# A change to a kernel

A Trainium2 kernel in Tile. Each change is traced through the code before it is run; then its result is given, and at the end why.

## The inputs

From the reference program:

~~~python
kernel_name = 'mk_gnn_ffn_d1_gnn_r8_071fa7'
~~~

The reference program's inputs, by name, type and shape:

~~~text
x: float32 [6250, 256]
src: int32 [100000]
dst: int32 [100000]
edge_attr_96: float32 [100000, 96]
L0_gnn_u: float32 [8, 64]
L0_gnn_W1: float32 [608, 1024]
L0_gnn_b1: float32 [1024]
L0_gnn_W2: float32 [1024, 256]
L0_gnn_b2: float32 [256]
L0_ffn_gate_w: float32 [256, 16]
L0_ffn_gate_b: float32 [16]
L0_ffn_w1: float32 [16, 256, 512]
L0_ffn_b1: float32 [16, 512]
L0_ffn_w2: float32 [16, 512, 256]
L0_ffn_b2: float32 [16, 256]
L0_ffn_gamma: float32 [256]
L0_ffn_beta: float32 [256]
~~~

## The kernel

This version passes the check below. Parts that the changes do not touch are left out, as marked.

~~~python
from contextlib import ExitStack
import concourse.bass as bass
import concourse.tile as tile
from concourse import mybir
from concourse.bass import IndirectOffsetOnAxis, ds
from concourse.masks import make_identity
from concourse._compat import with_exitstack
F32 = mybir.dt.float32
BF16 = mybir.dt.bfloat16
I32 = mybir.dt.int32
U32 = mybir.dt.uint32
AF = mybir.ActivationFunctionType
OP = mybir.AluOpType
AX = mybir.AxisListType
PSUM = bass.MemoryType.PSUM
DRAM = bass.MemoryType.DRAM
# ... lines 17 to 24 stand in the diff
FS = 5
SB = 256
NA = 14
# ... lines 28 to 34 stand in the diff
def kernel_body(
    ctx: ExitStack,
    tc: tile.TileContext,
    x: bass.AP,
    dst: bass.AP,
    edge: bass.AP,
    u: bass.AP,
    w1: bass.AP,
    b1: bass.AP,
# ... lines 44 to 52 left out
):
    nc = tc.nc
    N, D = x.shape
    E, EF = edge.shape
    GF = u.shape[1]
    HID = w1.shape[1]
    NE = gate_w.shape[1]
    NT = N // P
    EJ = E // P
    EP = P * RR
    DC = D // 128
    HC = HID // 128
    FF = 512
    FC = FF // 128
    W2O = DC * FF
    B1O = W2O + FC * D
    WROW = B1O + FC
# ... lines 70 to 83 stand in the diff
    y_d = dram.tile([2 * N, D], F32, name="y_d")
    def halves(o, i):
        return [(o[a:z], i[a:z]) for a, z in ((0, PA), (PA, P))]
    const = ctx.enter_context(tc.tile_pool(name="const", bufs=1))
    row_i = const.tile([128, 128], F32, name="row_i")
    nc.gpsimd.iota(row_i, pattern=[[1, 128]], base=0, channel_multiplier=0,
                   allow_small_or_imprecise_dtypes=True)
    part_i = const.tile([128, 1], F32, name="part_i")
    nc.gpsimd.iota(part_i, pattern=[[0, 1]], base=0, channel_multiplier=1,
                   allow_small_or_imprecise_dtypes=True)
    ident = const.tile([128, 128], F32, name="ident")
# ... lines 95 to 105 left out
    before = const.tile([128, 128], F32, name="before")
    eps_t = const.tile([P, 1], F32, name="eps_t")
    nc.vector.memset(eps_t, EPS)
    meta = ctx.enter_context(tc.tile_pool(name="meta", bufs=1))
    ne_n = meta.tile([P, NT], F32, name="ne_n")
    rc_n = meta.tile([P, NT], F32, name="rc_n")
# ... lines 112 to 115 left out
    cnt_f = meta.tile([P, NT], F32, name="cnt_f")
# ... lines 117 to 119 left out
    wgt = ctx.enter_context(tc.tile_pool(name="wgt", bufs=1))
    w1x = wgt.tile([128, DC, HID], F32, name="w1x")
    w1a = wgt.tile([EF, 3, HID], F32, name="w1a")
    w2s = wgt.tile([128, HC, D], F32, name="w2s")
    b1c = wgt.tile([128, HC], F32, name="b1c")
    c1 = wgt.tile([128, HC], F32, name="c1")
    u0 = wgt.tile([GF, 1], F32, name="u0")
    gws = wgt.tile([128, DC, NE], F32, name="gws")
    gbs = wgt.tile([P, NE], F32, name="gbs")
    b2b = wgt.tile([P, D], F32, name="b2b")
    fill = wgt.tile([128, DR], F32, name="fill")
# ... lines 131 to 135 left out
    rawp = edges.enter_context(tc.tile_pool(name="raw", bufs=2, side="right"))
# ... lines 137 to 142 left out
    def load_edges(i):
        c, s, n = chunks[i]
        e0, J = REG[c]
        raw = rawp.tile([P, RR, JS, EF], F32, name="raw")
        src = edge[e0:e0 + EP * J].rearrange("(p r j) f -> p r j f", p=P, j=J)
        for o, i_ in halves(raw[:, :, :n], src[:, :, s:s + n]):
            nc.sync.dma_start(o.rearrange("p r j f -> p r (j f)"), i_.rearrange("p r j f -> p r (j f)"))
        raws[i] = raw
    rwp = edges.enter_context(tc.tile_pool(name="rw", bufs=2, side="right"))
    ix = edges.enter_context(tc.tile_pool(name="ix", bufs=1, side="right"))
    chp = edges.enter_context(tc.tile_pool(name="ch", bufs=1, side="right"))
    banks = ctx.enter_context(ExitStack())
    eps = banks.enter_context(tc.tile_pool(name="eps", bufs=1, space=PSUM))
    mlp = ExitStack()
    ld = mlp.enter_context(tc.tile_pool(name="ld", bufs=2))
    ga = mlp.enter_context(tc.tile_pool(name="ga", bufs=4))
    wk = mlp.enter_context(tc.tile_pool(name="wk", bufs=2))
    htp = mlp.enter_context(tc.tile_pool(name="ht", bufs=HC + 1))
    gtp = mlp.enter_context(tc.tile_pool(name="gt", bufs=2))
    sm = mlp.enter_context(tc.tile_pool(name="sm", bufs=2))
    xrp = mlp.enter_context(tc.tile_pool(name="xr", bufs=1))
    pTp = banks.enter_context(tc.tile_pool(name="pT", bufs=2, space=PSUM))
    pHp = banks.enter_context(tc.tile_pool(name="pH", bufs=2, space=PSUM))
    pOp = banks.enter_context(tc.tile_pool(name="pO", bufs=2, space=PSUM))
# ... lines 167 to 194 stand in the diff
        k3, b3 = (t[c].rearrange("p r j -> p (r j)") for t in (keep, bar))
        nc.vector.tensor_tensor(k3, di[:, 0:L], di[:, 1:L + 1], op=OP.is_equal)
        nc.vector.tensor_scalar(b3, k3, 2.0, -1.0, op0=OP.mult, op1=OP.add)
# ... lines 198 to 228 stand in the diff
            rw = rwp.tile([P, RR, JS, 2 * EF], F32, name="rw")
            bcast = [P, RR, EF]
            for j in reversed(range(n)):
                x_j, su, mx = raw[:, :, j, :], rw[:, :, j, 0:EF], rw[:, :, j, EF:]
                if prev is None:
                    nc.scalar.copy(su, x_j)
                    nc.scalar.copy(mx, x_j)
                    prev = x_j, x_j
                else:
                    nc.vector.tensor_tensor(su, prev[0], keep[c][:, :, s + j, None].to_broadcast(bcast), op=OP.mult)
                    nc.vector.tensor_tensor(mx, prev[1], bar[c][:, :, s + j, None].to_broadcast(bcast), op=OP.min)
                    yield 1.9, False, None
                    nc.vector.tensor_tensor(su, su, x_j, op=OP.add)
                    nc.vector.tensor_tensor(mx, mx, x_j, op=OP.max)
                    prev = su, mx
# ... lines 244 to 261 stand in the diff
    def for_pe(fn):
        deferred.append((clock[0], fn))
    def tell_pe(now=False):
        while deferred and (now or deferred[0][0] < clock[0]):
            deferred.pop(0)[1]()
            told[0] = -1 if now else clock[0]
    def edge_stream():
        parts, of = [], 0
        def next_part():
            for cost in parts.pop(0)():
                yield cost
            stored[of] = not parts
        def ready():
            return not deferred and (clock[0] < 0 or told[0] < clock[0])
        for cost, whole, end in steps():
            yield cost
            if whole and parts and ready():
                yield from next_part()
            if end is not None:
                while parts:
                    tell_pe(True)
# ... lines 283 to 292 stand in the diff
            yield from next_part()
    chain = [None]
    def chain_runs(c):
        prev = prevs.pop(c)
        ct = chp.tile([P, RR, 2 * EF], F32, name="ct")
        kb, kp, kb2 = (chp.tile([P, RR], F32, name=nm) for nm in ("kbar", "kp", "kbar2"))
        def over_runs():
            nc.vector.tensor_scalar(kb, kall[:, c], 2.0, -1.0, op0=OP.mult, op1=OP.add)
            nc.vector.tensor_scalar(kb, kb, BIG, None, op0=OP.mult)
# ... lines 302 to 307 left out
            for r in reversed(range(RR - 1)):
                to = ct[:, r, 0:EF], ct[:, r, EF:]
# ... lines 310 to 316 left out
            over_runs.pk = pk = eps.tile([EF, 3, P], F32, name="ps")
# ... lines 318 to 339 left out
            over_runs.pc = pc = eps.tile([P, 2 * EF], F32, name="ps")
            for h in range(2):
                nc.tensor.transpose(pc[:, h * EF:(h + 1) * EF], chain[0][:, h, 1:], ident[:EF, :EF])
        def to_runs():
            tmp = chp.tile([P, RR, EF], F32, name="tmp")
            for h, k, o0, o1 in ((0, kp, OP.mult, OP.add), (1, kb2, OP.min, OP.max)):
                cs = ct[:, :, h * EF:(h + 1) * EF]
                nc.vector.tensor_tensor(tmp, over_runs.pc[:, None, h * EF:(h + 1) * EF].to_broadcast([P, RR, EF]),
                                        k[:, :, None].to_broadcast([P, RR, EF]), op=o0)
                nc.vector.tensor_tensor(cs, cs, tmp, op=o1)
                yield 1.9
            nc.gpsimd.dma_start(carry_d[EP * c:EP * (c + 1)].rearrange("(p r) f -> p r f", p=P), ct)
        return [over_runs, over_partitions, to_runs]
# ... lines 353 to 359 stand in the diff
        nc.vector.tensor_tensor(dsx, ident[:100, None, :100].to_broadcast([100, QB, 100]),
                                dsf[:, :, None].to_broadcast([100, QB, 100]), op=OP.mult)
        ps_b = eps.tile([P, NBK], F32, name="ps")
        nc.tensor.matmul(ps_b, ones[:100, :P], dsx.rearrange("p q k -> p (q k)"), start=True, stop=True)
        nc.scalar.copy(b1r, ps_b)
    nhalf = ix.tile([P, NT], F32, name="nhalf")
    acc1 = ix.tile([P, NT], F32, name="acc1")
    acc2 = ix.tile([P, NT], F32, name="acc2")
    blk_f = ix.tile([P, NT], F32, name="blk_f")
    blk_i = ix.tile([P, NT], I32, name="blk_i")
    rp = ix.tile([P, NT + 1], F32, name="rp")
# ... lines 371 to 378 left out
        nc.vector.tensor_scalar(before, row_i, part_i, None, op0=OP.is_gt)
# ... lines 380 to 382 left out
    def node_cols(b):
        g0 = sum(IB[:b])
        return GRP[g0 + IB[b] - 1][0], GRP[g0][1]
    def find_block(t):
        junk = ix.tile([P, NBK], BF16, name="junk")
        nc.scalar.activation(junk, b1r, AF.Sign, scale=-1.0, bias=nhalf[:, t:t + 1], accum_out=acc1[:, t:t + 1])
    def take_blocks(a, z):
        cols = slice(a, z)
        nc.vector.tensor_scalar(blk_f[:, cols], acc1[:, cols], float(NBK), 0.5, op0=OP.add, op1=OP.mult)
        nc.vector.tensor_scalar(blk_f[:, cols], blk_f[:, cols], -1.0, 0.0, op0=OP.add, op1=OP.max)
        nc.vector.tensor_copy(blk_i[:, cols], blk_f[:, cols])
        for t in reversed(range(a, z)):
            gbs_[t] = ix.tile([P, KB], I32, name="gb", bufs=4)
            nc.gpsimd.indirect_dma_start(out=gbs_[t], out_offset=None, in_=dst_b,
                                         in_offset=IndirectOffsetOnAxis(ap=blk_i[:, t:t + 1], axis=0))
    gbs_ = {}
    def find_edge(t):
        junk = ix.tile([P, NBK], BF16, name="junk")
        nc.scalar.activation(junk[:, :KB], gbs_.pop(t), AF.Sign, scale=-1.0, bias=nhalf[:, t:t + 1],
                             accum_out=acc2[:, t:t + 1])
    ends = {}
    def bounds(b):
        a, z = node_cols(b)
        n = z - a
        cols = slice(a, z)
        nc.vector.tensor_scalar(rp[:, cols], acc2[:, cols], float(KB), 0.5, op0=OP.add, op1=OP.mult)
        nc.vector.scalar_tensor_tensor(rp[:, cols], blk_f[:, cols], float(KB), rp[:, cols], op0=OP.mult, op1=OP.add)
        ends[b] = ps_e = pGp.tile([P, GS * NE], F32, name="pg")
        nc.tensor.matmul(ps_e[:, :n], sh, rp[:, cols], start=True, stop=False)
        nc.tensor.matmul(ps_e[:, :n], wrap, rp[:, a + 1:z + 1], start=False, stop=True)
    def counts(b):
        a, z = node_cols(b)
        cols = slice(a, z)
        cnt = ix.tile([P, NT], F32, name="cnt")[:, 0:z - a]
        nc.vector.tensor_sub(cnt, ends[b], rp[:, cols])
        nc.vector.scalar_tensor_tensor(cnt, cnt, nf, cnt_f[:, cols], op0=OP.mult, op1=OP.add)
# ... lines 419 to 424 stand in the diff
        cols = slice(a, z)
        c = region[sum(IB[:b + 1]) - 1]
        def tmp(name, dt=F32):
            return ix.tile([P, NT], dt, name=name)[:, 0:n]
        end = tmp("end")
        nc.vector.tensor_copy(end, ends[b][:, :n])
        ends[b] = end
        f, e0, J, q0, m = tmp("f"), tmp("e0"), tmp("J"), tmp("q0"), tmp("m")
        nc.vector.tensor_scalar(f, rp[:, cols], float(E - 1), None, op0=OP.min)
        nc.vector.memset(e0, float(REG[0][0]))
        nc.vector.memset(J, float(JR[0]))
        nc.vector.memset(q0, 0.0)
        for k in range(1, c + 1):
            nc.vector.tensor_scalar(m, f, float(REG[k - 1][0]), None, op0=OP.is_lt)
            for t, d in ((e0, REG[k][0] - REG[k - 1][0]), (J, JR[k] - JR[k - 1]), (q0, EP)):
                nc.vector.scalar_tensor_tensor(t, m, float(d), t, op0=OP.mult, op1=OP.add)
        q, q_i, rj = tmp("q"), tmp("q_i", I32), tmp("rj")
        nc.vector.reciprocal(rj, J)
        nc.vector.tensor_sub(q, f, e0)
        nc.vector.scalar_tensor_tensor(q, q, 0.5, rj, op0=OP.add, op1=OP.mult)
        nc.vector.tensor_scalar(q, q, -0.5, None, op0=OP.add)
        nc.vector.tensor_copy(q_i, q)
        nc.vector.tensor_copy(q, q_i)
        nc.vector.tensor_scalar(q, q, 1.0, None, op0=OP.add)
        nc.vector.tensor_mul(m, q, J)
        nc.vector.tensor_add(m, m, e0)
        nc.vector.scalar_tensor_tensor(cross[:, cols], end, nf, m, op0=OP.mult, op1=OP.is_gt)
        nc.vector.tensor_scalar(gate_m[:, cols], cross[:, cols], 2.0, -1.0, op0=OP.mult, op1=OP.add)
        nc.vector.tensor_scalar(gate_m[:, cols], gate_m[:, cols], BIG, None, op0=OP.mult)
        nc.vector.tensor_scalar(m, q, float(EP), -2.0 * EP, op0=OP.is_equal, op1=OP.mult)
        nc.vector.tensor_add(q, q, m)
        nc.vector.tensor_add(q, q, q0)
# ... lines 457 to 463 stand in the diff
    def take_x(g):
        a, z = GRP[g]
        xt = ld.tile([P, GS, D], F32, name="xt", bufs=3)
        nc.sync.dma_start(xt[:, :z - a], x[a * P:z * P].rearrange("(i p) d -> p i d", p=P))
        G[g]["xt"] = xt
    def stats_x(g, half):
        a, z = GRP[g]
        n, xt = z - a, G[g]["xt"]
        if half == 0:
            G[g]["mv"] = sm.tile([P, GS, 2], F32, name="mva")
        for i in range(n)[half * 2:half * 2 + 2]:
            bs = sm.tile([P, 6], F32, name="bsa")
            nc.vector.bn_stats(bs, xt[:, i, :])
            nc.vector.bn_aggr(G[g]["mv"][:, i, :], bs)
    def root_x(g):
        n = GRP[g][1] - GRP[g][0]
        G[g]["rs"] = rs = sm.tile([P, GS], F32, name="rsa")
        nc.scalar.activation(rs[:, :n], G[g]["mv"][:, :n, 1], AF.Sqrt, bias=eps_t)
# ... lines 482 to 494 left out
    def keep_x(g):
        n = GRP[g][1] - GRP[g][0]
        xt = G[g]["xt"]
        for i in range(n):
            nc.scalar.activation(xt[:, i, :], xt[:, i, :], AF.Identity, scale=G[g]["rs1"][:, i:i + 1],
                                 bias=G[g]["nb"][:, i:i + 1])
        nc.gpsimd.tensor_tensor(xt[:, :n], xt[:, :n], b2b[:, None, :].to_broadcast([P, n, D]), op=OP.add)
    def take_edges(c, g, i):
        t = GRP[g][0] + i
        if i == 0:
# ... lines 505 to 511 stand in the diff
        cg = ga.tile([P, 2 * EF], F32, name="cg")
        nc.gpsimd.indirect_dma_start(out=cg, out_offset=None, in_=carry_d[0:EP * (c + 1), :],
                                     in_offset=IndirectOffsetOnAxis(ap=next_i[:, t:t + 1], axis=0))
        G[g].setdefault("cg", []).append(cg)
    def join_edges(g, i):
        t, gi, cg = GRP[g][0] + i, G[g]["at"][:, i, :], G[g]["cg"][i]
        nc.vector.scalar_tensor_tensor(gi[:, 0:EF], cg[:, 0:EF], cross[:, t:t + 1], gi[:, 0:EF],
                                       op0=OP.mult, op1=OP.add)
        nc.vector.scalar_tensor_tensor(gi[:, EF:], cg[:, EF:], gate_m[:, t:t + 1], gi[:, EF:],
                                       op0=OP.min, op1=OP.max)
    def mask_edges(g, i):
        t, gi = GRP[g][0] + i, G[g]["at"][:, i, :]
        nc.scalar.activation(gi, gi, AF.Copy, scale=ne_n[:, t:t + 1])
        nc.scalar.activation(G[g]["a3"][:, i, :], gi[:, 0:EF], AF.Copy, scale=rc_n[:, t:t + 1])
    def turn(g, k):
        n = GRP[g][1] - GRP[g][0]
        if "inT" not in G[g]:
            G[g]["inT"] = wk.tile([128, DC + 3, GS * P], F32, name="inT")
        rows_k = 128 if k < DC else EF
        pT = pTp.tile([128, GS * P], F32, name="pT")
        for i in range(n):
            if k < DC:
                src = G[g]["xn"][:, i, k * 128:(k + 1) * 128]
            else:
                src = G[g]["a3"][:, i, :] if k == DC + 2 else G[g]["at"][:, i, (k - DC) * EF:(k - DC + 1) * EF]
            nc.tensor.transpose(pT[:rows_k, i * P:(i + 1) * P], src, ident[:P, :P])
        nc.scalar.copy(G[g]["inT"][:rows_k, k, :n * P], pT[:rows_k, :n * P])
# ... lines 539 to 541 left out
        pH = pHp.tile([128, GS * P], F32, name="pH")
# ... lines 543 to 552 left out
    def output(g, i):
        pO = pOp.tile([P, D], F32, name="pO")
# ... lines 555 to 559 left out
        nc.vector.tensor_add(xt[:, i, :], G[g]["pO"][i], xt[:, i, :])
# ... lines 561 to 574 left out
    def norm_b(g):
        a, z = GRP[g]
        G[g]["xr"] = xr = xrp.tile([P, GS, 2, DR], F32, name="xr")
# ... lines 578 to 587 left out
            nc.tensor.transpose(pT[:, i * P:(i + 1) * P], G[g]["xr"][:, i, 0, k * 128:(k + 1) * 128], ident[:P, :P])
# ... lines 589 to 613 left out
        G[g]["mk"] = mk = gtp.tile([P, GS, 2, NE], F32, name="mk")
# ... lines 615 to 630 left out
        n, xr, mk, dv = z - a, G[g]["xr"], G[g]["mk"], G[g]["dv"]
# ... lines 632 to 653 left out
    MB = {"x1": 0}
    def open_experts():
# ... lines 656 to 659 left out
        for nm, bufs in (("tb", 1), ("wp", 3), ("xg", 4), ("bk", 3)):
            MB[nm] = pools.enter_context(tc.tile_pool(name=nm, bufs=bufs, side="right"))
# ... lines 662 to 696 left out
        nc.vector.tensor_scalar(full, full, float(NA), 0.0, op0=OP.add, op1=OP.max)
# ... lines 698 to 703 left out
        pe = eps.tile([1, 2, n], F32, name="ps")
# ... lines 705 to 731 left out
        nc.vector.scalar_tensor_tensor(skip, jc, float(SB), skip, op0=OP.mult, op1=OP.add)
        nc.vector.tensor_scalar(jc, jc, float(SB), q, op0=OP.mult, op1=OP.min)
# ... lines 734 to 738 left out
        ps = pGp.tile([128, n], F32, name="pg")
# ... lines 740 to 747 left out
        t0 = MB["x1"]
# ... lines 749 to 759 left out
    BL = [{} for _ in range(NB)]
# ... lines 761 to 770 left out
    def turn_block(b):
# ... lines 772 to 778 left out
        BL[b]["to"] = to_i = MB["xg"].tile([128, 2], I32, name="to_i")
# ... lines 780 to 786 left out
    def run_block(b, end):
        xT, wt, xb = (BL[b][nm] for nm in ("xT", "wt", "xb"))
        hb = MB["bk"].tile([128, FC, SB], F32, name="hb")
        pB = [pHp.tile([128, 2, SB], F32, name="pH") for _ in range(FC // 2)]
# ... lines 791 to 803 left out
        pY = pOp.tile([128, 2, D], F32, name="pO")
# ... lines 805 to 811 left out
        for h in range(2):
            nc.scalar.activation(yb[:, h, :], yb[:, h, :], AF.Copy, scale=xb[:, h, D:D + 1])
            d = nc.gpsimd.indirect_dma_start(out=y_d[:, :],
                                             out_offset=IndirectOffsetOnAxis(ap=BL[b]["to"][:, h:h + 1], axis=0),
# ... lines 816 to 818 left out
            nc.gpsimd.memset(gap, 0.0)
        if b + 3 < end:
            load_block(b + 3)
    tasks = []
    def at_slot(T, fn, *a, cost=0.0):
        tasks.append((T, len(tasks), fn, a, cost))
    stream = edge_stream()
# ... lines 826 to 837 stand in the diff
            at_slot(B + m, hidden, g, m)
        for i in range(n):
            at_slot(B + HC + i, output, g, i)
    for g, (a, z) in enumerate(GRP):
        B, n = SLOTS * g, z - a
        if g:
            if g > 1:
                at_slot(B - 17, take_x, g)
                at_slot(B - 14, stats_x, g, 0, cost=1.2)
                at_slot(B - 13, stats_x, g, 1, cost=1.2)
            at_slot(B - 11, root_x, g)
# ... lines 849 to 860 stand in the diff
                at_slot(B - 3 + k - DC, turn, g, k)
        for i in range(n):
            at_slot(B + HC + 1 + i, residual, g, i, cost=1.1)
# ... lines 864 to 871 stand in the diff
        at_slot(B + SLOTS + 6, logits, g)
        at_slot(B + SLOTS + 7, choose, g, cost=2.2)
        at_slot(B + SLOTS + 8, rank, g, cost=1.3)
        at_slot(B + SLOTS + 9, rank_2, g)
        at_slot(B + SLOTS + 10, place, g, cost=1.5)
        for i in range(n):
            at_slot(B + SLOTS + 10 + i // 2, send, g, i)
    T = SLOTS * (NG - 3) + 21
# ... lines 880 to 883 left out
    for b in range(3):
        at_slot(T + 4 + b, load_block, b)
    T = SLOTS * (NG - 1) + HC + GRP[-1][1] - GRP[-1][0]
    at_slot(T, turn_block, 0)
    for b in range(NA):
        at_slot(T + 1.6 * b, run_block, b, NB)
    at_slot(T + 13, count_all)
    at_slot(T + 14, table_rest)
# ... lines 892 to 908 stand in the diff
        at_slot(T + 1, counts, b, cost=1.0)
    def fill_rows():
        nc.vector.memset(fill[:, D + 1:], float(2 * N))
        for h in range(SB // 128):
# ... lines 913 to 976 stand in the diff
        dst_v = dst.rearrange("(a b) -> a b", b=P)
        for lo in range(0, N, NC):
            acc = [wk.tile([128, DC + 3, GS * P], F32, name="inT").rearrange("p k n -> p (k n)")[:EF + 1] for _ in range(2)]
            nc.vector.memset(acc[0], 0.0)
            nc.vector.memset(acc[1], -BIG)
            with tc.For_i(0, EJ, 1) as i:
                nc.vector.memset(et[:, EF:], 1.0)
                nc.sync.dma_start(et[:, 0:EF], edge[ds(i * P, P), :])
# ... lines 985 to 996 left out
            for n0 in range(0, min(NC, N - lo), P):
                n = min(P, NC - n0, N - lo - n0)
                po = pOp.tile([P, D], F32, name="pO")
                for h in range(2):
                    nc.tensor.transpose(po[:n, h * (EF + 1):(h + 1) * (EF + 1)], acc[h][:, n0:n0 + n],
                                        ident[:EF + 1, :EF + 1])
                nc.scalar.copy(ob[:n].rearrange("p h f -> p (h f)"), po[:n, 0:2 * (EF + 1)])
                nc.sync.dma_start(rows_d[lo + n0:lo + n0 + n, :].rearrange("p (h f) -> p h f", h=2), ob[:n, :, 0:EF])
# ... lines 1005 to 1036 stand in the diff
        T, credit = 0, SLOT
        clock[0] = 0
# ... lines 1039 to 1050 stand in the diff
            fn(*args)
            credit -= cost
        for b in range(NA, NS):
            run_block(b, NS)
            if b % 3 == 0 and b // 3 - NA // 3 - 1 <= NT // FS:
                load_x1()
    with tc.If(nc.values_load(MB["more"][0:1, 0:1]) != 0):
# ... lines 1058 to 1066 left out
    with tc.tile_pool(name="yl", bufs=4) as yl, tc.tile_pool(name="ft", bufs=3) as ft, \
            tc.tile_pool(name="fm", bufs=FS + 2) as fm, tc.manual_schedule():
        ys, outs, sums = {}, {}, {}
        def load_y(t0):
            ys[t0] = [yl.tile([P, FS, D], F32, name="yk%d" % k) for k in range(2)]
# ... lines 1072 to 1085 left out
        def norm_y(t0):
# ... lines 1087 to 1090 left out
            outs[t0] = o = ft.tile([P, FS, D], F32, name="o")
# ... lines 1092 to 1099 left out
        for t0 in range(0, 3 * FS, FS):
            load_y(t0)
        for t0 in range(0, NT, FS):
# ... lines 1103 to 1109 left out
def kernel(x, src, dst, edge_attr_96, L0_gnn_u, L0_gnn_W1, L0_gnn_b1, L0_gnn_W2, L0_gnn_b2,
# ... lines 1111 to 1130 left out
    for name, a in given.items():
        a = _np.ascontiguousarray(a)
        arrays[f"in_{name}_dram"] = a
        args.append(nc.dram_tensor(f"in_{name}_dram", a.shape, _mybir.dt.from_np(a.dtype), kind="ExternalInput").ap())
    args.append(nc.dram_tensor("out_0_dram", _np.shape(x), _mybir.dt.float32, kind="ExternalOutput").ap())
# ... lines 1136 to 1139 left out
~~~

## The check

Each version is built for the chip and then run in the instruction-level simulator with its race detector on. The run must end, and the outputs must be finite and agree with the reference within bounds. A version can fail by a data race, a semaphore race, a deadlock, NaN or inf, wrong values, a read of memory that it has not written, or a refusal by the build. The simulator fills memory that was never written with NaN and refuses most reads of bytes that still belong to an earlier tile. Tile gives a tile its slot at its first write; tiles of one tag take their slots in the order in which the code first writes them, while other ready work may be reordered; a deadlock over slots is found when the kernel is built.

## Change 1, to the kernel above

~~~diff
--- before.py
+++ after.py
@@ -17,8 +17,10 @@
 P = 125
 PA = 80
 RR = 8
-JR = (5, 5, 5, 10, 11, 22, 28, 14)
-GR = (1, 1, 1, 2, 2, 3, 2, 1)
+GW = 2
+WE = 20
+JR = (6, 5, 5, 10, 21, 20, 28)
+GR = (1, 1, 1, 2, 3, 2, 1)
 JS = 3
 KB = 250
 GS = 4
@@ -28,7 +30,7 @@
 NS = 57
 SLOTS = 12
 SLOT = 4.6
-IB = (1, 2, 3, 3, 4)
+IB = (1, 1, 1, 2, 3, 5)
 BIG = 3.4028234663852886e38
 EPS = 1e-05
 @with_exitstack
@@ -70,14 +72,16 @@
     NB = (2 * N - NE) // SB + NE
     DR = D + 2
     NG = (NT + GS - 1) // GS
-    PAD = max(0, N - EP * JR[0])
-    REG = [(E - EP * sum(JR[:c + 1]), j) for c, j in enumerate(JR)]
-    GRP = [(max(0, NT - GS * (g + 1)), NT - GS * g) for g in range(NG)]
-    assert N == NT * P and E == EJ * P and EP * sum(JR) == E and NT % FS == 0 and sum(GR) == NG and sum(IB) == NG
+    ER = EP * sum(JR)
+    REG = [(ER - EP * sum(JR[:c + 1]), j) for c, j in enumerate(JR)]
+    N0 = NT - GS * (NG - 1)
+    GRP = [(GS * (NG - 1 - g), GS * (NG - 1 - g) + (GS if g else N0)) for g in range(NG)]
+    assert N == NT * P and E == EJ * P and ER % (E // 100) == 0 and NT % FS == 0 and GW + sum(GR) == NG and sum(IB) == NG
     assert NA <= -(-(2 * (N - P * GRP[-2][1]) - NE * (SB - 1)) // SB)
     assert NT <= GS * NE and wpack.shape[1] == WROW and D == DC * 128 and GF <= 128 and EF <= 128
+    assert N0 == 2 and GW == 2 and WE <= RR * JS and P * GRP[GW - 1][0] <= EP * JR[0] <= ER // 2 and all(i == 1 for i in IB[:GW])
     dram = ctx.enter_context(tc.tile_pool(name="dram", bufs=1, space=DRAM))
-    rows_d = dram.tile([PAD + E, 2 * EF], F32, name="rows_d")
+    rows_d = dram.tile([ER, 2 * EF], F32, name="rows_d")
     carry_d = dram.tile([len(JR) * EP, 2 * EF], F32, name="carry_d")
     x1_d = dram.tile([N, D], F32, name="x1_d")
     xg_d = dram.tile([NE * N, DR], F32, name="xg_d")
@@ -167,28 +171,26 @@
     pGp = banks.enter_context(tc.tile_pool(name="pG", bufs=1, space=PSUM))
     nf = ix.tile([P, 1], F32, name="nf")
     misfit = ix.tile([1, 1], I32, name="misfit")
+    shift = ix.tile([1, 1], I32, name="shift")
     early = rwp.tile([P, RR, JS, 2 * EF], F32, name="rw").rearrange("p r j f -> p (r j f)")
-    ids100 = early[:100, 0:E // 100 + 1].bitcast(I32)
-    viol = early[:100, E // 100 + 1:2 * (E // 100) + 1]
+    L100 = E // 100
+    ids100 = early[:100, 0:L100 + WE].bitcast(I32)
+    viol = early[:100, L100 + WE:3 * L100 + WE].rearrange("p (h k) -> p h k", h=2)
     limit = ix.tile([100, 1], F32, name="limit")
+    low = ix.tile([100, 1], F32, name="low")
     dis = [ix.tile([P, RR * J + 1], I32, name="di%d" % c) for c, (e0, J) in enumerate(REG)]
     def load_all_ids():
-        L = E // 100
+        L = L100
         nc.vector.memset(ids100[:, L:], N)
-        src = bass.AP(tensor=dst.tensor, offset=dst.offset, ap=[[L, 100], [1, L + 1]])
+        src = bass.AP(tensor=dst.tensor, offset=dst.offset, ap=[[L, 100], [1, L + WE]])
         nc.scalar.dma_start(ids100[0:99], src[0:99])
         nc.scalar.dma_start(ids100[99:100, 0:L], src[99:100, 0:L])
     def load_ids(c):
         e0, J = REG[c]
         L, di = RR * J, dis[c]
         src = bass.AP(tensor=dst.tensor, offset=dst.offset + e0, ap=[[L, P], [1, L + 1]])
-        if c == 0:
-            nc.vector.memset(di[:, L:], N)
-            nc.scalar.dma_start(di[0:P - 1], src[0:P - 1])
-            nc.scalar.dma_start(di[P - 1:P, 0:L], src[P - 1:P, 0:L])
-        else:
-            for o, i in halves(di, src):
-                nc.sync.dma_start(o, i)
+        for o, i in halves(di, src):
+            nc.sync.dma_start(o, i)
     def mark_runs(c):
         J = JR[c]
         L, di = RR * J, dis[c]
@@ -198,31 +200,47 @@
         nc.vector.tensor_scalar(b3, b3, BIG, None, op0=OP.mult)
         nc.vector.tensor_reduce(kall[:, c], keep[c], AX.X, OP.min)
     def limits():
+        nc.vector.tensor_scalar(low, part_i[:100], float(ER // L100), float(P * GRP[GW - 1][0]), op0=OP.is_equal, op1=OP.mult)
         nc.vector.memset(limit, 2.0 * N)
         at_p = ix.tile([100, 1], F32, name="at_p")
         for c in range(len(JR) - 1):
-            lo, q = P * GRP[sum(GR[:c + 1]) - 1][0], REG[c][0] // (E // 100) - 1
-            assert REG[c][0] % (E // 100) == 0
+            lo, q = P * GRP[GW + sum(GR[:c + 1]) - 1][0], REG[c][0] // L100 - 1
+            assert REG[c][0] % L100 == 0
             nc.vector.tensor_scalar(at_p, part_i[:100], float(q), float(lo - 2 * N), op0=OP.is_equal, op1=OP.mult)
             nc.vector.tensor_add(limit, limit, at_p)
+    def check_order():
+        L = L100
+        nc.vector.tensor_tensor(viol[:, 0, :], ids100[:, 0:L], ids100[:, 1:L + 1], op=OP.is_gt)
+        nc.vector.tensor_tensor(viol[:, 1, :], ids100[:, 0:L], ids100[:, WE:L + WE], op=OP.is_equal)
+        nc.vector.scalar_tensor_tensor(viol[:, 1, :], ids100[:, 0:L], float(P * GRP[GW - 1][0]), viol[:, 1, :],
+                                       op0=OP.is_ge, op1=OP.mult)
     def check_fit():
-        L = E // 100
-        red = ix.tile([100, 2], F32, name="red")
-        nc.vector.tensor_tensor(viol, ids100[:, 0:L], ids100[:, 1:L + 1], op=OP.is_gt)
-        nc.vector.tensor_reduce(red[:, 0:1], viol, AX.X, OP.max)
+        L = L100
+        red = ix.tile([100, 3], F32, name="red")
+        nc.vector.tensor_reduce(red[:, 0:1], viol.rearrange("p h k -> p (h k)"), AX.X, OP.max)
         nc.vector.tensor_tensor(red[:, 1:2], ids100[:, L - 1:L], limit, op=OP.is_ge)
-        ps_v = eps.tile([P, 2], F32, name="ps")
+        nc.vector.tensor_tensor(red[:, 2:3], ids100[:, 0:1], low, op=OP.is_lt)
+        ps_v = eps.tile([P, 3], F32, name="ps")
         nc.tensor.matmul(ps_v, ones[:100, :P], red, start=True, stop=True)
         bad = ix.tile([P, 1], F32, name="bad")
         nc.vector.tensor_reduce(bad, ps_v, AX.X, OP.add)
         nc.vector.tensor_scalar(misfit, bad[0:1, :], 1.0, None, op0=OP.min)
+        nc.vector.tensor_scalar(shift, bad[0:1, :], 1.0, float(EP * JR[0]), op0=OP.min, op1=OP.mult)
         nc.vector.tensor_scalar(nf, bad, 0.0, None, op0=OP.is_equal)
     prevs = {}
     stored = [False] * len(JR)
+    def rows_of(c):
+        n, r0 = EP * JR[c], EP * sum(JR[:c])
+        if c:
+            return rows_d[r0:r0 + n, :]
+        if not away:
+            away.append(nc.sync.value_load(shift[0:1, 0:1], min_val=0, max_val=n))
+        return rows_d[ds(away[0], n), :]
+    away = []
     def steps():
         for i, (c, s, n) in enumerate(chunks):
             e0, J = REG[c]
-            if c and s + n == J:
+            if s + n == J:
                 mark_runs(c)
                 yield 1.5, False, None
             raw, prev = raws.pop(i), prevs.pop(c, None)
@@ -244,18 +262,15 @@
                     if j:
                         yield 1.9, True, None
             prevs[c] = prev
-            r0 = PAD + EP * sum(JR[:c])
-            to = rows_d[r0:r0 + EP * J].rearrange("(p r j) f -> p r j f", p=P, j=J)
+            to = rows_of(c).rearrange("(p r j) f -> p r j f", p=P, j=J)
             for o, i_ in halves(to[:, :, s:s + n], rw[:, :, :n]):
                 nc.sync.dma_start(o.rearrange("p r j f -> p r (j f)"), i_.rearrange("p r j f -> p r (j f)"))
             if i + 2 < len(chunks):
-                (later.append if c == s == 0 else load_edges)(i + 2)
+                load_edges(i + 2)
                 c2, s2, n2 = chunks[i + 2]
                 if c2 and s2 + n2 == JR[c2]:
                     load_ids(c2)
             yield 1.9, True, c if s == 0 else None
-    later = []
-    between = []
     clock = [-1]
     told = [-1]
     deferred = []
@@ -283,10 +298,6 @@
                     yield from next_part()
                 parts, of = chain_runs(end), end
                 yield from next_part()
-                while end == 0 and parts:
-                    between.pop(0)()
-                    tell_pe(True)
-                    yield from next_part()
         while parts:
             while not ready():
                 yield None
@@ -353,7 +364,7 @@
     NBK = E // KB
     QB = NBK // 100
     dsf = ix.tile([100, QB], F32, name="dsf")
-    dsx = early[:100, 2 * (E // 100) + 1:2 * (E // 100) + 1 + QB * 100].rearrange("p (q k) -> p q k", k=100)
+    dsx = early[:100, 3 * L100 + WE:3 * L100 + WE + QB * 100].rearrange("p (q k) -> p q k", k=100)
     b1r = ix.tile([P, NBK], F32, name="b1r")
     def block_starts():
         nc.vector.tensor_copy(dsf, ids100[:, 0:E // 100].rearrange("p (q k) -> p q k", k=KB)[:, :, 0])
@@ -419,6 +430,61 @@
         nc.vector.tensor_scalar(ne_n[:, cols], cnt, 1.0, None, op0=OP.min)
         nc.vector.tensor_scalar(rc_n[:, cols], cnt, 1.0, None, op0=OP.max)
         nc.vector.reciprocal(rc_n[:, cols], rc_n[:, cols])
+        if b < GW:
+            nc.vector.tensor_scalar(nw[:, a - W0:z - W0], ne_n[:, cols], nf, None, op0=OP.mult)
+    W0 = GRP[GW - 1][0]
+    nw = ix.tile([P, NT - W0], F32, name="nw")
+    win_i = ix.tile([P, NT - W0], I32, name="win_i")
+    flat = edge.rearrange("e f -> (e f)")[:, None]
+    base = []
+    def index_windows(g):
+        a, z = GRP[g]
+        n = z - a
+        def tmp(name):
+            return ix.tile([P, NT], F32, name=name)[:, 0:n]
+        end, at_f, thr = tmp("end"), tmp("f"), tmp("m")
+        nc.vector.tensor_copy(end, ends[g][:, :n])
+        ends[g] = end
+        nc.vector.tensor_scalar(at_f, end, float(-WE), 0.0, op0=OP.add, op1=OP.max)
+        nc.vector.tensor_scalar(win_i[:, a - W0:z - W0], at_f, float(EF), None, op0=OP.mult)
+        nc.vector.tensor_sub(thr, rp[:, a:z], at_f)
+        G[g]["mk"] = mk = ix.tile([P, GS, 2, WE], F32, name="mk", bufs=2)
+        nc.vector.tensor_tensor(mk[:, :n, 0], row_i[:P, None, 0:WE].to_broadcast([P, n, WE]),
+                                thr[:, :, None].to_broadcast([P, n, WE]), op=OP.is_ge)
+        nc.vector.tensor_scalar(mk[:, :n, 1], mk[:, :n, 0], -1.0, BIG, op0=OP.add, op1=OP.mult)
+        G[g]["at"] = ld.tile([P, GS, 2 * EF], F32, name="at")
+        G[g]["a3"] = wk.tile([P, GS, EF], F32, name="a3")
+    def take_window(g, i, w):
+        j = GRP[g][0] - W0 + i
+        nc.gpsimd.indirect_dma_start(out=w.rearrange("p k f -> p (k f)"), out_offset=None, in_=flat,
+                                     in_offset=IndirectOffsetOnAxis(ap=win_i[:, j:j + 1], axis=0))
+        G[g].setdefault("win", []).append(w)
+    def cut_window(g, i, k0, k1):
+        for k in range(k0, k1):
+            w = G[g]["win"][i][:, k, :]
+            nc.scalar.activation(w, w, AF.Copy, scale=G[g]["mk"][:, i, 0, k:k + 1])
+    def cut_window_2(g, i, k0, k1):
+        w = G[g]["win"][i][:, k0:k1, :]
+        nc.vector.tensor_tensor(w, w, G[g]["mk"][:, i, 0, k0:k1, None].to_broadcast([P, k1 - k0, EF]), op=OP.mult)
+    def sum_window(g, i):
+        nc.vector.tensor_reduce(G[g]["at"][:, i, 0:EF], G[g]["win"][i].rearrange("p k f -> p f k"), AX.X, OP.add)
+    def sum_window_2(g, i):
+        G[g].setdefault("pw", []).append(pOp.tile([P, D], F32, name="pO")[:, 0:EF])
+        for k in range(WE):
+            nc.tensor.matmul(G[g]["pw"][i], ident[:P, :P], G[g]["win"][i][:, k, :], start=(k == 0), stop=(k == WE - 1))
+    def max_window(g, i):
+        w = G[g]["win"][i]
+        nc.vector.tensor_tensor(w, w, G[g]["mk"][:, i, 1, :, None].to_broadcast([P, WE, EF]), op=OP.add)
+        nc.vector.tensor_reduce(G[g]["at"][:, i, EF:], w.rearrange("p k f -> p f k"), AX.X, OP.max)
+    def mask_window(g, i):
+        t, gi = GRP[g][0] + i, G[g]["at"][:, i, :]
+        j = t - W0
+        parts = [(gi, gi, base[0][:, j, :])]
+        if "pw" in G[g]:
+            parts = [(gi[:, 0:EF], G[g]["pw"][i], base[0][:, j, 0:EF]), (gi[:, EF:], gi[:, EF:], base[0][:, j, EF:])]
+        for o, v, b in parts:
+            nc.vector.scalar_tensor_tensor(o, v, nw[:, j:j + 1], b, op0=OP.mult, op1=OP.add)
+        nc.scalar.activation(G[g]["a3"][:, i, :], gi[:, 0:EF], AF.Copy, scale=rc_n[:, t:t + 1])
     def index_nodes(b):
         a, z = node_cols(b)
         n = z - a
@@ -457,7 +523,7 @@
         nc.vector.tensor_scalar(next_i[:, cols], q, nf, 0.0, op0=OP.mult, op1=OP.max)
         nc.vector.scalar_tensor_tensor(m, e0, -2.0, f, op0=OP.mult, op1=OP.add)
         nc.vector.scalar_tensor_tensor(m, J, float(-EP), m, op0=OP.mult, op1=OP.add)
-        nc.vector.tensor_scalar(m, m, float(PAD + E), None, op0=OP.add)
+        nc.vector.tensor_scalar(m, m, float(ER), None, op0=OP.add)
         nc.vector.tensor_sub(m, m, node_i[:, cols])
         nc.vector.scalar_tensor_tensor(first_i[:, cols], m, nf, node_i[:, cols], op0=OP.mult, op1=OP.add)
     G = [{} for _ in GRP]
@@ -505,7 +571,7 @@
             G[g]["at"] = ld.tile([P, GS, 2 * EF], F32, name="at")
             G[g]["a3"] = wk.tile([P, GS, EF], F32, name="a3")
         nc.gpsimd.indirect_dma_start(out=G[g]["at"][:, i, :], out_offset=None,
-                                     in_=rows_d[0:PAD + EP * sum(JR[:c + 1]), :],
+                                     in_=rows_d[0:EP * sum(JR[:c + 1]), :],
                                      in_offset=IndirectOffsetOnAxis(ap=first_i[:, t:t + 1], axis=0))
     def take_carry(c, g, i):
         t = GRP[g][0] + i
@@ -826,12 +892,12 @@
     def edges_until(c):
         while not stored[c]:
             tell_pe(True)
-            next(stream)
+            next(stream, None)
     def run_edges(us):
         while us > 0:
             tell_pe(True)
             us -= next(stream) or 0.0
-    region = [c for c, k in enumerate(GR) for _ in range(k)]
+    region = [None] * GW + [c for c, k in enumerate(GR) for _ in range(k)]
     for g, (a, z) in enumerate(GRP):
         B, n = SLOTS * g, z - a
         for m in range(HC):
@@ -849,12 +915,19 @@
             at_slot(B - 10, scale_x, g, cost=0.5)
             at_slot(B - 9, norm_x, g)
             for i in range(n):
-                at_slot(B - 9 + i // 2, take_edges, region[g], g, i)
-                at_slot(B - 9 + i // 2, take_carry, region[g], g, i)
+                if g >= GW:
+                    at_slot(B - 9 + i // 2, take_edges, region[g], g, i)
+                    at_slot(B - 9 + i // 2, take_carry, region[g], g, i)
+                else:
+                    for h in range(2):
+                        at_slot(max(0, B - 13 + 2 * i + h), cut_window, g, i, h * WE // 2, (h + 1) * WE // 2)
+                    at_slot(B - 11 + 2 * i, sum_window, g, i, cost=2.2)
+                    at_slot(B - 11 + 2 * i, max_window, g, i, cost=4.4)
+                    at_slot(B - 11 + 2 * i, mask_window, g, i, cost=0.4)
             at_slot(B - 7, keep_x, g)
             for k in range(DC):
                 at_slot(B - 6 + k, turn, g, k)
-            for i in range(n):
+            for i in range(n if g >= GW else 0):
                 at_slot(B - 6 + i // 2, join_edges, g, i, cost=0.6)
                 at_slot(B - 5 + i // 2, mask_edges, g, i)
             for k in range(DC, DC + 3):
@@ -864,8 +937,6 @@
         early = GS - n
         at_slot(B + SLOTS + 1 - early, root_b, g)
         at_slot(B + SLOTS + 2 - early, scale_b, g, cost=0.3)
-        if n < GS:
-            B += 1
         at_slot(B + SLOTS + 3, norm_b, g)
         for k in range(DC):
             at_slot(B + SLOTS + 4 + k, turn_b, g, k)
@@ -892,17 +963,15 @@
     at_slot(T + 15, table_rest_2)
     at_slot(T + 16, open_x1)
     assert 1.6 * (NA - 3) > 16
-    for b in range(1, len(IB)):
+    for b in range(GW, len(IB)):
         a, z = node_cols(b)
         U = max(0, SLOTS * (sum(IB[:b]) - 1) - 10 - (z - a))
         for i, t in enumerate(reversed(range(a, z))):
-            if b > 1:
-                at_slot(U + i, find_block, t)
-                at_slot(U + i + GS + 3, find_edge, t)
+            at_slot(U + i, find_block, t)
+            at_slot(U + i + GS + 3, find_edge, t)
         for t0 in range(z - GS, a - GS, -GS):
             t1 = t0 + GS
-            if b > 1:
-                at_slot(U + z - t1 + GS, take_blocks, max(t0, a), t1, cost=0.5)
+            at_slot(U + z - t1 + GS, take_blocks, max(t0, a), t1, cost=0.5)
         T = max(0, SLOTS * sum(IB[:b]) - 12)
         at_slot(T, bounds, b, cost=0.4)
         at_slot(T + 1, index_nodes, b, cost=4.0)
@@ -913,64 +982,58 @@
             nc.gpsimd.dma_start(xg_d.rearrange("(e n) d -> n e d", n=N)[h * 128:(h + 1) * 128],
                                 fill[:, None, :].to_broadcast([128, NE, DR]))
     at_slot(7, fill_rows)
-    def bulk_1():
-        nc.gpsimd.dma_start(w1x, w1[0:D].rearrange("(k p) h -> p k h", p=128))
-        nc.gpsimd.dma_start(w1a, w1[D:D + 3 * EF].rearrange("(k p) h -> p k h", p=EF))
-        G[0]["w1u"] = w1u = xrp.tile([P, GS, 2, DR], F32, name="xr").rearrange("p i k d -> p (i k d)")[:GF, 0:HID]
+    def loads_1():
+        take_x(0)
+        nc.sync.dma_start(w1x, w1[0:D].rearrange("(k p) h -> p k h", p=128))
+        nc.sync.dma_start(w1a, w1[D:D + 3 * EF].rearrange("(k p) h -> p k h", p=EF))
+        take_x(1)
+        load_ids(0)
+    def loads_2():
         nc.gpsimd.dma_start(w1u, w1[D + 3 * EF:D + 3 * EF + GF])
         nc.gpsimd.dma_start(u0, u[0:1].rearrange("a g -> g a"))
         nc.gpsimd.dma_start(b1c, b1.rearrange("(k p) -> p k", p=128))
-        nc.gpsimd.dma_start(b2b, bass.AP(tensor=b2.tensor, offset=b2.offset, ap=[[0, P], [1, D]]))
-    def bulk_2():
-        nc.gpsimd.dma_start(w2s, w2.rearrange("(k p) d -> p k d", p=128))
-        nc.gpsimd.dma_start(gws, gate_w.rearrange("(k p) e -> p k e", p=128))
-        nc.gpsimd.dma_start(gbs, bass.AP(tensor=gate_b.tensor, offset=gate_b.offset, ap=[[0, P], [1, NE]]))
-    def between_1():
-        index_nodes(0)
-        for i in range(GS):
-            take_edges(0, 0, i)
-    def between_2():
-        stats_x(0, 0)
-        stats_x(0, 1)
-        root_x(0)
-    between += [between_1, between_2]
-    a, z = node_cols(0)
-    a1, z1 = node_cols(1)
+    def loads_3():
+        nc.sync.dma_start(w2s, w2.rearrange("(k p) d -> p k d", p=128))
+        nc.sync.dma_start(b2b, bass.AP(tensor=b2.tensor, offset=b2.offset, ap=[[0, P], [1, D]]))
+        nc.sync.dma_start(gws, gate_w.rearrange("(k p) e -> p k e", p=128))
+        nc.sync.dma_start(gbs, bass.AP(tensor=gate_b.tensor, offset=gate_b.offset, ap=[[0, P], [1, NE]]))
+    a, z = GRP[0]
+    a1, z1 = GRP[1]
+    base.append(xrp.tile([P, GS, 2, DR], F32, name="xr").rearrange("p i k d -> p (i k d)")[:, 0:(NT - W0) * 2 * EF]
+                .rearrange("p (t f) -> p t f", f=2 * EF))
+    w1u = chp.tile([P, RR, 2 * EF], F32, name="ct").rearrange("p r f -> p (r f)")[:GF, 0:HID]
     with tc.manual_schedule():
         load_all_ids()
-        load_edges(0)
-        load_ids(0)
-        nc.vector.memset(fill, 0.0)
-        if PAD:
-            nc.scalar.dma_start(rows_d[0:PAD].rearrange("(i p) f -> p i f", p=P),
-                                fill[:P, None, 0:2 * EF].to_broadcast([P, PAD // P, 2 * EF]))
-        load_edges(1)
-        take_x(0)
+        loads_1()
+        nc.gpsimd.memset(base[0], 0.0)
+        loads_2()
         more_constants()
         limits()
         nc.scalar.copy(gap, eps_t[0:1])
-        mark_runs(0)
+        nc.vector.memset(fill, 0.0)
         block_starts()
+        check_order()
         for t in reversed(range(a, z)):
             find_block(t)
-        run_edges(3.0)
         take_blocks(a, z)
-        run_edges(3.0)
+        for t in reversed(range(a1, z1)):
+            find_block(t)
         check_fit()
+        take_blocks(z1 - 2, z1)
+        stats_x(0, 0)
         for t in reversed(range(a, z)):
             find_edge(t)
-        for t in reversed(range(a1, z1)):
-            find_block(t)
-        bulk_1()
-        run_edges(7.5)
         bounds(0)
-        take_blocks(z1 - GS, z1)
-        edges_until(0)
+        index_windows(0)
+        for i in range(z - a):
+            take_window(0, i, rawp.tile([P, RR, JS, EF], F32, name="raw").rearrange("p r j f -> p (r j) f")[:, 0:WE])
+        take_blocks(a1, z1 - 2)
+        root_x(0)
         scale_x(0)
         norm_x(0)
     with tc.If(nc.values_load(misfit[0:1, 0:1]) != 0):
         NC = (DC + 3) * GS * P - 1
-        space = ld.tile([P, GS, 2 * EF], F32, name="at").rearrange("p i f -> p (i f)")
+        space = chp.tile([P, RR, EF], F32, name="tmp").rearrange("p r f -> p (r f)")
         et, ob = space[:, 0:EF + 1], space[:, P:P + 2 * (EF + 1)].rearrange("p (h f) -> p h f", h=2)
         far, df = space[0:1, P:2 * P], space[0:1, 3 * P:4 * P]
         dt_ = space[0:1, 4 * P:5 * P].bitcast(I32)
@@ -1005,32 +1068,42 @@
                 for t in range((lo + n0) // P, (lo + n0 + n - 1) // P + 1):
                     q0, q1 = max(lo + n0, t * P), min(lo + n0 + n, (t + 1) * P)
                     nc.sync.dma_start(cnt_f[q0 - t * P:q1 - t * P, t:t + 1], ob[q0 - lo - n0:q1 - lo - n0, 0, EF:])
+        nc.sync.dma_start(base[0], rows_d[W0 * P:NT * P].rearrange("(i p) f -> p i f", p=P))
+        nc.vector.tensor_scalar(nw, cnt_f[:, W0:], 1.0, None, op0=OP.min)
+        for t in range(NT - W0):
+            nc.vector.tensor_scalar(base[0][:, t, :], base[0][:, t, :], nw[:, t:t + 1], None, op0=OP.mult)
     with tc.manual_schedule():
         counts(0)
-        for i in range(GS):
-            take_carry(0, 0, i)
-        load_edges(later.pop())
-        take_x(1)
-        bulk_2()
+        for k in range(DC):
+            turn(0, k)
+        loads_3()
+        for t in reversed(range(a1, z1)):
+            find_edge(t)
+        for i in range(z - a):
+            cut_window_2(0, i, WE // 2, WE)
+            cut_window(0, i, 0, WE // 2)
+            sum_window_2(0, i)
+            if i == 0:
+                bounds(1)
+        index_windows(1)
+        for h in range(2):
+            rw = rwp.tile([P, RR, JS, 2 * EF], F32, name="rw").rearrange("p r j f -> p (r j f)")
+            pair = rw.rearrange("p (h k f) -> p h k f", h=2, f=EF)
+            for i in range(2):
+                take_window(1, 2 * h + i, pair[:, i, 0:WE])
+        for i in range(z - a):
+            max_window(0, i)
+            mask_window(0, i)
         ps_u = eps.tile([128, HC], F32, name="ps")
         for m in range(HC):
-            nc.tensor.matmul(ps_u[:, m:m + 1], G[0]["w1u"][:, m * 128:(m + 1) * 128], u0, start=True, stop=True)
+            nc.tensor.matmul(ps_u[:, m:m + 1], w1u[:, m * 128:(m + 1) * 128], u0, start=True, stop=True)
         nc.vector.tensor_add(c1, ps_u, b1c)
-        for k in range(DC):
+        counts(1)
+        for k in range(DC, DC + 3):
             turn(0, k)
         keep_x(0)
-        run_edges(3.0)
-        for i in range(GS):
-            run_edges(1.5)
-            join_edges(0, i)
-            mask_edges(0, i)
-        for k in range(DC, DC + 3):
-            turn(0, k)
-        for t in reversed(range(z1 - GS, z1)):
-            find_edge(t)
-        take_blocks(a1, z1 - GS)
-        for t in reversed(range(a1, z1 - GS)):
-            find_edge(t)
+        load_edges(0)
+        load_edges(1)
         stats_x(1, 0)
         stats_x(1, 1)
         tasks.sort(key=lambda t: t[:2])
@@ -1039,12 +1112,13 @@
         for slot, _, fn, args, cost in tasks:
             while slot > T:
                 tell_pe()
-                while credit > 0:
+                while credit > 0 and T >= SLOTS * (GW - 1) - 4:
                     cost_e = next(stream, None)
                     if cost_e is None:
                         break
                     credit -= cost_e
-                T, credit = T + 1, min(credit, 0.0) + SLOT
+                g = min(T // SLOTS, NG - 1)
+                T, credit = T + 1, min(credit, 0.0) + SLOT * (GRP[g][1] - GRP[g][0]) / GS
                 clock[0] = T
             if fn is take_edges:
                 edges_until(args[0])
~~~

### Trace

1. The diff in order.
- Constants: GW=2, WE=20, JR now 7 regions, GR 7 entries, IB six entries.
- Shapes: ER replaces E in REG; GRP puts the short group first; rows_d becomes [ER, 2·EF] with no PAD.
- ids100, viol, dsx are views of one "rw" tile; new `low`, `shift`.
- load_ids and mark_runs are uniform for all regions; limits, check_order and check_fit alter.
- rows_of gives region 0 a register offset; `later` and `between` go.
- Window functions: tiles nw, win_i, mk (ix), base (xr), windows in raw and rw, sums in pO.
- Task slots, the start-up blocks, the fallback's scratch ("tmp") and its base load alter; the stream starts at T≥8.

2. Sizes. EP=1000 and the old JR sums to 100, so E=100000. NG is 13 and the assert N0==2 gives NT=50, N=6250. New JR: 6+5+5+10+21+20+28=95, so ER=95000. GR sums to 11, plus 2 gives 13; IB sums to 13. GRP[0]=(48,50), GRP[1]=(44,48), GRP[2]=(40,44), last (0,4). 5500 ≤ 6000 ≤ 47500 and 95000 % 1000 = 0. The printed asserts that can be formed hold.

3. The early tile, taking EF=96 from the argument name: 8·3·2·96 = 4608 floats. ids100 takes 0:1020, viol 1020:3020, dsx 3020:3420. Row 98 of the load ends at 98000+1020, inside dst; row 99 loads 1000 and keeps the memset of N in its last 20. Every byte read by `ids100[:, WE:L + WE]` is written.

4. Does the fit test guard the windows? `low` at partition 95 is 5500, so ids[95000] below 5500 is a misfit; nodes under 5500 then lie within ER. The second viol plane flags ids[k]==ids[k+20] for ids≥5500, so a window of 20 holds each run. `red` has three columns, all written before the matmul. A node whose rp equals exactly 95000 and is below 5500 would index row 6000 of a 6000-row view; that needs an empty node at that boundary, a corner case of the data.

5. Row addresses. `first_i` = f−2·e0−EP·J+ER; for c=0, e0=89000, J=6: f−178000−6000+95000 = f−89000, rows 0..5999. For c=1, e0=84000, J=5: f−78000, so 84000 goes to 6000, which is r0. This agrees with rows_of.

6. Without PAD, does region 0 spoil the fallback's node rows? `shift` is 6000 on a misfit, so region 0 goes to rows 6000..11999. Nodes below 5500 read rows below 5500. Rows 5500..6249 were copied to `base[0]` inside the If. Region 1's write overlaps the shifted one, and neither is used on a misfit. The register is loaded from `shift`, written in check_fit, and Tile's tracking covers DRAM tiles.

7. Region 0's last flag now compares ids[94999] with ids[95000] and may be 1. A carry from beyond ER can only touch that node, which is ≥5500 and read through windows. The chain's start value is in omitted lines, so its finiteness cannot be checked here.

8. Gather bounds. `win_i` = max(end−20,0)·96; end ≤100000 gives 99980·96+1920 = 9600000, exactly the flat size, and the product is below 2^24. With unsorted ids the Sign sums still bound rp to 0..100000. Each gather moves 1920 elements from a one-element row view; the Trainium skill does not say how the builder takes that.

9. Window arithmetic. thr = rp−at, mask k≥thr. cut multiplies by 0/1, then max adds 0 or −BIG: 0−BIG is finite. An empty node gives −BIG·0 plus base 0. For group 0, j=4,5; for group 1, j=0..3; nw has six columns, each filled by counts. On a misfit counts writes nw=0 after base was scaled, so base alone stays. `base[0]` is memset before the If.

10. Are halves cut before use? Group 0: cut_window_2 does 10:20, cut_window 0:10, then sum_window_2. Group 1: i=0 cuts at slot 0, sum at 1; i=1 cuts at 1 and 2, sum at 3; i=3 cuts at 5 and 6, sum at 7. turn for k≥DC runs at 9, 10 and 11.

11. Slots, raw (bufs 2): two windows of group 0, last read by max_window(0,·), then load_edges(0), load_edges(1). rw (bufs 2): early, then two pair tiles; the first takes the free slot, the second follows early, whose last reader is check_fit. Their last reader is slot 7; the stream's first rw tile comes at T=8 at the earliest, after those tasks were issued. No cycle.

12. xr (bufs 1): base is last read at slot 7, norm_b(0) comes at 15. ct: w1u is read by ps_u before the stream makes its ct. "tmp": the fallback ends before to_runs. "at": group 0, group 1, then take_edges at 15. These close by code order.

13. gb (bufs 4): 49,48,47,46, then find_edge pops 49,48 before 45,44 are taken. b=2: U=0, gathers at 4, find_edge 7..10, bounds 12, index_nodes 13, take_edges 15. b=3: U=6, gathers at 10, after the last find_edge of b=2 in task order. b=5: find_edge ends at 80, bounds 84.

14. PSUM. pw uses both pO slots, read by mask_window(0,·) before any output. Each sum is 20 matmuls with start only on the first, in its own tile, as the Trainium skill's PSUM page asks of a group; no other group opens in that bank. pg: end is copied out in index_windows before bounds(1). The in0 PSUM, in1 SBUF operand of mask_window is one PSUM input, allowed for VectorE.

15. "end", "f" and "m" have one buffer: counts(0) reads end before index_windows(1) rewrites the tag, counts(1) before index_nodes(2).

16. The short first group: stats_x(0,0) covers both tiles; root_b at 11 keeps the same margin through `early`. rank and place bodies are left out; whether they assume a full first group cannot be seen. Space: mk adds 1280 bytes per partition, while ids, keep and bar shrink by about 480.

17. Forecast: no printed line leads to a fault. The riskiest new access is the overlapping gather through `flat`, whose bounds are closed by `float(-WE), 0.0, op0=OP.add, op1=OP.max`; next is the shifted region 0 write, closed by `rows_d[ds(away[0], n), :]`. A pass is expected.

Verdict before the run: it passes the check (chance of passing: 73 in 100).

### Result

The version passed the check. It also gave the right result on a Trainium2 chip.

## Why change 1 passed

A near version deadlocked:

~~~text
DeadlockException: Deadlock detected!
Tile rw_1204 (needed by I-1207, InstTensorTensor from kernel.py::247) is waiting for a slot of tag 'rw' (without tag= or offset=, a tile's tag is its name) of pool 'rw' (bufs=2); all of that tag's slots are held by rw_1095, rw_1102.
Tile pH_1263 (needed by I-1264, InstMatmult from kernel.py::604) is waiting for a slot of tag 'pH' (without tag= or offset=, a tile's tag is its name) of pool 'pH' (bufs=2); all of that tag's slots are held by pH_1211, pH_1238.
If the tiles on a line above must be live at the same time, raise bufs= for their tag or give some of them another tag.
  line 1202, in kernel: with _tile.TileContext(nc) as tc:
~~~

From that version to this one (the hunks that bear on the fault; 8 others are left out):

~~~diff
--- before.py
+++ after.py
@@ -1105,5 +1113,5 @@
             while slot > T:
                 tell_pe()
-                while credit > 0:
+                while credit > 0 and T >= SLOTS * (GW - 1) - 4:
                     cost_e = next(stream, None)
                     if cost_e is None:
~~~

The likeliest place to break is the two-slot "rw" tag under `tc.manual_schedule()`. Before the task loop, two "rw" tiles receive group 1's windows through `take_window(1, 2 * h + i, pair[:, i, 0:WE])`. Their last VectorE readers are `sum_window` and `max_window`, at slots 1, 3, 5 and 7. The stream takes "rw" tiles too.

In the near version `while credit > 0:` lets the stream run from T=0. The first chunk's `nc.vector.tensor_tensor(su, prev[0], ...)` then precedes those readers on VectorE's queue, and its `nc.scalar.copy(su, x_j)` precedes the later `cut_window` calls on ScalarE's. Both slots are held, and VectorE cannot reach the `max_window` that would free one.

The message fits: rw_1204 waits while rw_1095 and rw_1102, likely the two window tiles, hold the slots. The pH line is likely a consequence, if the copies out of pH, which are in left-out lines, stand behind the stalled work.

Here `T >= SLOTS * (GW - 1) - 4` gives T≥8, so every slot-7 reader is issued before the first stream chunk. The other differing lines (PAD, `shift`, `rows_of`, `next(stream, None)`) do not touch this tag; that guard alone cures it is not run. The rule, slots against issue order, comes from the code and the message.

The trace in hindsight. Step 11 decided it: "Their last reader is slot 7; the stream's first rw tile comes at T=8". Recounted, `max_window` of group 1's last tile is at 12-11+6=7, and the guard is 12·1-4=8. Step 17 nevertheless named the gather and the shifted write as riskiest, not this slot order.

Step 3 rested on a guessed EF; steps 7 and 16 on left-out lines; step 8 on an unknown of the builder. The run settles that the build takes the gather and that space suffices. The chip's right result supports the gather there too. Step 4's empty node at edge 95000, and the fallback of steps 6 and 9 if these inputs fit, remain not run.

To carry over. When a manually scheduled change lends a pool's slots to a new use, list the last reader of each borrowed tile in issue order and check that the old user's first write is issued after it.
